# First full version of a hand-synchronised graph-attention layer: layer norm, score prologue, and a two-tile software pipeline across all five engines

A Trainium2 kernel in raw Bass, reviewed for correctness before it was run.

## The reference

~~~python
import numpy as np
import jax
import jax.numpy as jnp
def _softmax(x, axis=-1):
    return jax.nn.softmax(x, axis=axis)
def _gelu(x):
    return jax.nn.gelu(x, approximate=True)
def _silu(x):
    return jax.nn.silu(x)
def _sigmoid(x):
    return jax.nn.sigmoid(x)
def _layernorm(x, axis=-1, eps=1e-05):
    m = jnp.mean(x, axis=axis, keepdims=True)
    v = jnp.var(x, axis=axis, keepdims=True)
    return (x - m) / jnp.sqrt(v + eps)
def _scatter_add(tgt, idx, src, axis=0):
    return tgt.at[idx].add(src)
def _segment_sum(src, seg, n):
    return jax.ops.segment_sum(src, seg, n)
kernel_name = 'mk_adj_preln_d1_adj_r2_7c0a4e'
def setup_inputs(seed: int=0):
    np.random.seed(seed)
    _w = jnp.asarray
    def _rec_inputs():
        import jax
        import jax.numpy as jnp
        _gk = jax.random.key(seed)
        x = -0.0002928 + 1 * jax.random.normal(jax.random.fold_in(_gk, 1), (2048, 256), jnp.float32)
        _a = jax.random.bernoulli(jax.random.fold_in(_gk, 2), 0.00195312, (2048, 2048))
        _a = jnp.logical_or(_a, jnp.eye(2048, dtype=bool))
        _af = _a.astype(jnp.float32)
        _af = _af * jax.random.uniform(jax.random.fold_in(_gk, 3), (2048, 2048), jnp.float32, 0.05, 1000000000.0)
        adj = _af
        return (x, adj)
    x, adj = _rec_inputs()
    def _L0_gnn_setup():
        import jax, jax.numpy as jnp
        import numpy as np
        N_HEADS = 4
        N_HIDDEN = 256
        SLOPE = 0.01
        NEG = -1000000000.0
        key = jax.random.key(seed)
        k1, k2, k3, k4 = jax.random.split(key, 4)
        N, F_IN = (4096, 256)
        h = jax.random.normal(k1, (N, F_IN), dtype=jnp.float32)
        W = jax.random.normal(k2, (F_IN, N_HIDDEN * N_HEADS), dtype=jnp.float32) * 0.05
        a = jax.random.normal(k3, (N_HEADS, 2 * N_HIDDEN, 1), dtype=jnp.float32) * 0.05
        adj_mat = jnp.where(jax.random.uniform(k4, (N, N)) < 0.01, 0.0, NEG).astype(jnp.float32)
        return {'h': h, 'adj_mat': adj_mat, 'W': W, 'a': a}
    _L0_gnn_all = _L0_gnn_setup()
    _L0_gnn_in = {k: v for k, v in _L0_gnn_all.items() if k in ('W', 'a')}
    del _L0_gnn_all
    return {'x': x, 'adj': adj, 'L0_gnn_W': _L0_gnn_in['W'], 'L0_gnn_a': _L0_gnn_in['a']}
def reference(x, adj, L0_gnn_W, L0_gnn_a):
    import jax
    import jax.numpy as jnp
    def _L0_gnn_ref(h, adj_mat, W, a):
        import jax, jax.numpy as jnp
        import numpy as np
        N_HEADS = 4
        N_HIDDEN = 256
        SLOPE = 0.01
        NEG = -1000000000.0
        N = h.shape[0]
        ht = (h @ W).reshape(N, N_HEADS, N_HIDDEN).transpose(1, 0, 2)
        a_src = a[:, :N_HIDDEN, 0]
        a_dst = a[:, N_HIDDEN:, 0]
        src = jnp.einsum('hnd,hd->hn', ht, a_src)
        dst = jnp.einsum('hnd,hd->hn', ht, a_dst)
        e = jax.nn.leaky_relu(src[:, :, None] + dst[:, None, :], SLOPE) + adj_mat[None]
        att = jax.nn.softmax(e, axis=-1)
        h_prime = jnp.einsum('hij,hjd->hid', att, ht)
        return h_prime.mean(axis=0)
    h = jnp.maximum(_layernorm(x, axis=-1), 0.0)
    x = x + _L0_gnn_ref(h, adj, L0_gnn_W, L0_gnn_a)
    return x
_drawn_inputs = setup_inputs
def setup_inputs(seed=0):
    import zlib
    import numpy as np
    out = dict(_drawn_inputs(seed))
    spreads = {}
    factors = {}
    for name, (base, spread) in spreads.items():
        noise = np.random.default_rng([zlib.crc32(name.encode()), seed]).standard_normal(out[name].shape)
        drawn = base * np.exp(spread * noise) if base else spread * noise
        out[name] = jnp.asarray(drawn.astype(out[name].dtype))
    for name, factor in factors.items():
        out[name] = (out[name] * factor).astype(out[name].dtype)
    return out
~~~

## The kernel

A first version; none has passed the check yet.

The kernel computes pre-layer-norm, four-head graph attention over 2048 nodes and the residual in one launch, with every semaphore placed by hand. The leaky ReLU is split into a broadcast row term, a per-row ReLU term and the adjacency. The attention weights are transposed on the tensor engine and multiplied as scaled fp16 hi/lo pairs. To fit SBUF, the setup buffers share space with `wt`, `e` and `biased`, and the prologue overlaps the `dst_rows` copies with the first score rows so that the pipeline is already full when the tile loops begin.

~~~python
from contextlib import ExitStack
import concourse.bass as bass
from concourse import mybir
ALU = mybir.AluOpType
ACT = mybir.ActivationFunctionType
F32 = mybir.dt.float32
F16 = mybir.dt.float16
P = 128
EPS = 1e-5
FLT_MAX = 3.4028235e38
SLOPE = 0.01
H_SCALE = 2.0 ** 11
W_SCALE = 2.0 ** 14
def gat_layer(nc, x, adj, W, a, out):
    N, F = x.shape
    HEADS, D2, _ = a.shape
    D = D2 // 2
    TILES = N // P
    KC = F // P
    HALF = TILES // 2
    GROUPS = 2 * HEADS
    NH = HEADS * TILES
    LB = 4
    BATCHES = TILES // LB
    DBLK = N // 2 // 512
    MM_PER_GROUP = KC * TILES // GROUPS
    assert HEADS == 4 and KC == 2 and D == F and N == 2048
    HI_ON_DVE = (3, 7)
    ctx = ExitStack()
    with ctx:
        def sb(name, shape, dt):
            return ctx.enter_context(nc.sbuf_tensor(name, shape, dt))
        def sem(name):
            return ctx.enter_context(nc.semaphore(name))
        dst_rows = sb("dst_rows", [P, HEADS, N], F32)
        h_hi = sb("h_hi", [P, TILES, F], F16)
        h_lo = sb("h_lo", [P, TILES, F], F16)
        w_sb = sb("w_sb", [P, KC, HEADS * D], F32)
        src_col = sb("src_col", [P, NH], F32)
        adj_sb = sb("adj_sb", [P, 2, N], F32)
        biased = sb("biased", [P, 2, N], F32)
        e = sb("e", [P, HEADS, N], F32)
        wt = sb("wt", [P, 2, 2, TILES, HEADS * P], F16)
        u_sb = sb("u_sb", [P, KC, HEADS * P], F32)
        neg_max = sb("neg_max", [P, HEADS], F32)
        row_sum = sb("row_sum", [P, 2, HEADS], F32)
        row_inv = sb("row_inv", [P, 2, HEADS], F32)
        x_res = sb("x_res", [P, 2, F], F32)
        o_sb = sb("o_sb", [P, 2, F], F32)
        ident = sb("ident", [P, P], F32)
        mean_var = sb("mean_var", [P, TILES, 2], F32)
        stats = sb("stats", [P, TILES, 6], F32)
        var_eps = sb("var_eps", [P, TILES], F32)
        std = sb("std", [P, TILES], F32)
        rstd = sb("rstd", [P, TILES], F32)
        newton = sb("newton", [P, TILES], F32)
        wa = sb("wa", [P, KC, 2, HEADS], F32)
        wa_rep = biased[:, 1, 0:KC * HEADS * P].rearrange("p (k h m) -> p k h m", k=KC, h=HEADS)
        x_sb = wt[:, 0, 0, :, :].rearrange("p c m -> p (c m)").bitcast(F32).rearrange("p (t f) -> p t f", t=TILES)
        h_sb = wt[:, 0, 1, :, :].rearrange("p c m -> p (c m)").bitcast(F32).rearrange("p (t f) -> p t f", t=TILES)
        a_sb = wt[:, 1, 0, 0:TILES // 2, :].rearrange("p c m -> p (c m)").bitcast(F32).rearrange(
            "p (h s d) -> p h s d", h=HEADS, s=2)
        prod = wt[:, 1, 1, :, :].bitcast(F32)
        hT = e[:, 2:4, :]
        tp = ctx.enter_context(nc.psum_tensor("tp", [P, 2, HALF * P], F32))
        u_ps = ctx.enter_context(nc.psum_tensor("u_ps", [P, KC, HEADS * P], F32))
        f_ps = ctx.enter_context(nc.psum_tensor("f_ps", [P, HEADS, D], F32))
        pair = [u_ps[:, :, :].rearrange("p k m -> p (k m)"), f_ps[:, :, :].rearrange("p h d -> p (h d)")]
        src_ps = tp[:, 0, 0:NH]
        x_batch_in = [sem(f"x_batch_in{k}") for k in range(BATCHES)]
        w_in = sem("w_in")
        a_in = sem("a_in")
        adj_in = [sem(f"adj_in{u}") for u in range(2)]
        x_res_in = [sem(f"x_res_in{u}") for u in range(2)]
        out_written = [sem(f"out_written{u}") for u in range(2)]
        ident_zero = sem("ident_zero")
        ident_ready = sem("ident_ready")
        ln_step = sem("ln_step")
        var_ready = sem("var_ready")
        std_ready = sem("std_ready")
        z_ready = sem("z_ready")
        h_ready = sem("h_ready")
        hT_in_psum = sem("hT_in_psum")
        hT_ready = sem("hT_ready")
        h_split = sem("h_split")
        wa_done = sem("wa_done")
        wa_ready = sem("wa_ready")
        src_in_psum = sem("src_in_psum")
        src_ready = sem("src_ready")
        dst_in_psum = sem("dst_in_psum")
        dst_ready = sem("dst_ready")
        relu_done = sem("relu_done")
        biased_done = sem("biased_done")
        max_done = sem("max_done")
        exp_done = sem("exp_done")
        transposed = sem("transposed")
        hi_by_act = sem("hi_by_act")
        hi_by_dve = sem("hi_by_dve")
        lo_done = sem("lo_done")
        u_done = sem("u_done")
        u_copied = sem("u_copied")
        final_done = sem("final_done")
        inv_step = sem("inv_step")
        inv_done = sem("inv_done")
        acc_step = sem("acc_step")
        acc_done = sem("acc_done")
        block = ctx.enter_context(nc.Block())
        def wait(eng, s, count):
            if not (isinstance(count, int) and count <= 0):
                eng.wait_ge(s, count)
        x_t = x.rearrange("(t p) f -> p t f", p=P)
        @block.sync
        def _(sp):
            for k in range(BATCHES):
                sp.dma_start(x_sb[:, LB * k:LB * (k + 1), :], x_t[:, LB * k:LB * (k + 1), :]).then_inc(
                    x_batch_in[k], 16)
            def load_tile(t, u):
                wait(sp, biased_done, HEADS * (t - 1))
                sp.dma_start(adj_sb[:, u, :], adj[bass.ts(t, P), :]).then_inc(adj_in[u], 16)
                wait(sp, acc_done, t - 1)
                sp.dma_start(x_res[:, u, :], x[bass.ts(t, P), :]).then_inc(x_res_in[u], 16)
            def store_tile(t, u):
                sp.wait_ge(acc_done, t + 1)
                sp.dma_start(out[bass.ts(t, P), :], o_sb[:, u, :]).then_inc(out_written[u], 16)
            load_tile(0, 0)
            load_tile(1, 1)
            with sp.Fori(1, TILES // 2) as p:
                for u in range(2):
                    sp.wait_ge(biased_done, HEADS * (2 * p + u - 1))
                    sp.dma_start(adj_sb[:, u, :], adj[bass.ts(2 * p + u, P), :]).then_inc(adj_in[u], 16)
                    sp.wait_ge(acc_done, 2 * p + u - 1)
                    sp.dma_start(out[bass.ts(2 * p + u - 2, P), :], o_sb[:, u, :]).then_inc(out_written[u], 16)
                    sp.dma_start(x_res[:, u, :], x[bass.ts(2 * p + u, P), :]).then_inc(x_res_in[u], 16)
            store_tile(TILES - 2, 0)
            store_tile(TILES - 1, 1)
            for u in range(2):
                sp.wait_ge(out_written[u], 16 * (TILES // 2))
        @block.gpsimd
        def _(pool):
            nc.gpsimd.memset(ident[:, :], 0.0).then_inc(ident_zero, 1)
            pool.wait_ge(ident_zero, 1)
            nc.gpsimd.affine_select(out=ident[:, :], in_=ident[:, :], compare_op=ALU.not_equal, fill=1.0,
                                    base=0, pattern=[[-1, P]], channel_multiplier=1).then_inc(ident_ready, 1)
            def add_bias(n, h, u, p):
                if h == 0:
                    pool.wait_ge(adj_in[u], 16 * (p + 1))
                wait(pool, max_done, n - 1)
                nc.gpsimd.tensor_tensor(biased[:, h % 2, :], adj_sb[:, u, :], dst_rows[:, h, :],
                                        ALU.add).then_inc(biased_done, 1)
            for n in range(2 * HEADS):
                if n < HEADS:
                    pool.wait_ge(dst_ready, 2 * n + 2)
                if n == 1:
                    pool.wait_ge(dst_ready, 2 * HEADS)
                add_bias(n, n % HEADS, n // HEADS, 0)
            with pool.Fori(1, TILES // 2) as p:
                for u in range(2):
                    for h in range(HEADS):
                        add_bias(HEADS * (2 * p + u) + h, h, u, p)
        @block.tensor
        def _(pe):
            def transpose_group(t, g):
                h, half = g // 2, g % 2
                pe.wait_ge(exp_done, HEADS * t + h + 1)
                wait(pe, lo_done, GROUPS * t + g - 1)
                for b in range(HALF):
                    c = HALF * half + b
                    last = pe.transpose(tp[:, g % 2, b * P:(b + 1) * P], e[:, h, c * P:(c + 1) * P], ident[:, :])
                last.then_inc(transposed, 1)
            def weighted_sum(t, u, g):
                f, quarter = g // (GROUPS // KC), g % (GROUPS // KC)
                if g == 0:
                    pe.wait_ge(lo_done, GROUPS * t + GROUPS - 1)
                if g == 2:
                    pe.wait_ge(lo_done, GROUPS * t + GROUPS)
                if quarter == 0:
                    wait(pe, u_copied, KC * (t - 1) + f + 1)
                for c in range(MM_PER_GROUP * quarter, MM_PER_GROUP * (quarter + 1)):
                    hi = h_hi[:, c, f * P:(f + 1) * P]
                    lo = h_lo[:, c, f * P:(f + 1) * P]
                    pe.matmul(u_ps[:, f, :], hi, wt[:, u, 0, c, :], start=(c == 0), stop=False)
                    pe.matmul(u_ps[:, f, :], hi, wt[:, u, 1, c, :], start=False, stop=False)
                    last = pe.matmul(u_ps[:, f, :], lo, wt[:, u, 0, c, :], start=False, stop=(c == TILES - 1))
                if quarter == GROUPS // KC - 1:
                    last.then_inc(u_done, 1)
            def final_products(t):
                pe.wait_ge(u_copied, KC * (t + 1))
                wait(pe, acc_done, t)
                for h in range(HEADS):
                    for k in range(KC):
                        last = pe.matmul(f_ps[:, h, :], u_sb[:, k, h * P:(h + 1) * P], w_sb[:, k, h * D:(h + 1) * D],
                                         start=(k == 0), stop=(k == KC - 1))
                last.then_inc(final_done, 1)
            def step(t, u, transposes=True, sums=True, finals=True):
                for g in range(GROUPS):
                    if transposes:
                        transpose_group(t, g)
                    if sums:
                        weighted_sum(t - 1, 1 - u, g)
                    if finals and g == 1:
                        final_products(t - 2)
            pe.wait_ge(ident_ready, 1)
            for k in range(BATCHES):
                pe.wait_ge(h_ready, k + 1)
                wait(pe, hT_ready, k - 1)
                for f in range(KC):
                    for b in range(LB):
                        at = (f * LB + b) * P
                        last = pe.transpose(pair[k % 2][:, at:at + P], h_sb[:, LB * k + b, f * P:(f + 1) * P],
                                            ident[:, :])
                last.then_inc(hT_in_psum, 1)
            pe.wait_ge(hT_ready, BATCHES)
            pe.wait_ge(wa_ready, 1)
            for t in range(TILES):
                for k in range(KC):
                    last = pe.matmul(src_ps[:, HEADS * t:HEADS * (t + 1)], hT[:, k, t * P:(t + 1) * P],
                                     wa[:, k, 0, :], start=(k == 0), stop=(k == KC - 1))
            last.then_inc(src_in_psum, 1)
            for r in range(2 * HEADS):
                h, half = r // 2, r % 2
                wait(pe, dst_ready, r - 1)
                for b in range(DBLK):
                    j = (half * DBLK + b) * 512
                    for k in range(KC):
                        last = pe.matmul(pair[r % 2][:, b * 512:(b + 1) * 512], wa_rep[:, k, h, :],
                                         hT[:, k, j:j + 512], start=(k == 0), stop=(k == KC - 1))
                last.then_inc(dst_in_psum, 1)
            pe.wait_ge(h_split, 1)
            pe.wait_ge(dst_ready, 2 * HEADS)
            step(0, 0, sums=False, finals=False)
            step(1, 1, finals=False)
            with pe.Fori(1, TILES // 2) as p:
                for u in range(2):
                    step(2 * p + u, u)
            step(TILES, 0, transposes=False)
            step(TILES + 1, 1, transposes=False, sums=False)
        @block.scalar
        def _(act):
            act.dma_start(w_sb[:, :, :], W.rearrange("(k p) n -> p k n", p=P)).then_inc(w_in, 16)
            act.dma_start(a_sb.rearrange("p h s d -> p (h s d)"), a.rearrange("h d o -> o (h d)").to_broadcast(
                [P, HEADS * 2 * D])).then_inc(a_in, 16)
            act.wait_ge(var_ready, 1)
            nc.scalar.activation(std[:, :], var_eps[:, :], ACT.Sqrt).then_inc(std_ready, 1)
            for k in range(BATCHES):
                act.wait_ge(z_ready, k + 1)
                nc.scalar.activation(h_sb[:, LB * k:LB * (k + 1), :], x_sb[:, LB * k:LB * (k + 1), :],
                                     ACT.Relu).then_inc(h_ready, 1)
                act.wait_ge(hT_in_psum, k + 1)
                nc.scalar.copy(hT[:, :, 512 * k:512 * (k + 1)],
                               pair[k % 2].rearrange("p (f j) -> p f j", f=KC)).then_inc(hT_ready, 1)
            def relu(n, h):
                if isinstance(n, int) and n < HEADS:
                    act.wait_ge(dst_ready, 2 * h + 2)
                    if n == 0:
                        act.wait_ge(src_ready, 1)
                    if n == 2:
                        act.wait_ge(dst_ready, 2 * HEADS)
                wait(act, transposed, 2 * (n - HEADS) + 2)
                nc.scalar.activation(e[:, h, :], dst_rows[:, h, :], ACT.Relu, bias=src_col[:, bass.ds(n, 1)],
                                     scale=(1 - SLOPE) / SLOPE).then_inc(relu_done, 1)
            def exp(n, h, u, t):
                act.wait_ge(max_done, n + 1)
                if h == 0:
                    wait(act, inv_done, t)
                nc.scalar.activation(e[:, h, :], e[:, h, :], ACT.Exp, bias=neg_max[:, h:h + 1], scale=-1.0,
                                     accum_out=row_sum[:, u, h:h + 1]).then_inc(exp_done, 1)
            def split_hi(t, u, g):
                h, half = g // 2, g % 2
                act.wait_ge(transposed, GROUPS * t + g + 1)
                if g == 0:
                    wait(act, u_done, KC * (t - 1))
                nc.scalar.activation(wt[:, u, 0, HALF * half:HALF * (half + 1), h * P:(h + 1) * P],
                                     tp[:, g % 2, :].rearrange("p (c i) -> p c i", c=HALF),
                                     ACT.Copy, scale=W_SCALE).then_inc(hi_by_act, 1)
            def copy_u(t, f):
                act.wait_ge(u_done, KC * t + f + 1)
                wait(act, final_done, t)
                nc.scalar.copy(u_sb[:, f, :], u_ps[:, f, :]).then_inc(u_copied, 1)
            def slot(t, u, h):
                if 2 * h not in HI_ON_DVE:
                    split_hi(t, u, 2 * h)
                static = isinstance(t, int)
                if h == 0 and not (static and t < 2):
                    copy_u(t - 2, 1)
                if h == 2 and not (static and t < 1):
                    copy_u(t - 1, 0)
                h1, h3 = (h + 1) % HEADS, (h + 3) % HEADS
                n = HEADS * t + h
                if not (static and n + 1 >= NH):
                    exp(n + 1, h1, u if h1 else 1 - u, t)
                if 2 * h + 1 not in HI_ON_DVE:
                    split_hi(t, u, 2 * h + 1)
                if not (static and n + 3 >= NH):
                    relu(n + 3, h3)
            relu(0, 0)
            relu(1, 1)
            exp(0, 0, 0, 0)
            relu(2, 2)
            for t in range(2):
                for h in range(HEADS):
                    slot(t, t, h)
            with act.Fori(1, TILES // 2 - 1) as p:
                for u in range(2):
                    for h in range(HEADS):
                        slot(2 * p + u, u, h)
            for t in range(TILES - 2, TILES):
                for h in range(HEADS):
                    slot(t, t % 2, h)
            copy_u(TILES - 2, 1)
            copy_u(TILES - 1, 0)
            copy_u(TILES - 1, 1)
        @block.vector
        def _(dve):
            steps = [0]
            def link(ins):
                steps[0] += 1
                ins.then_inc(ln_step, 1)
                dve.wait_ge(ln_step, steps[0])
            for k in range(BATCHES):
                dve.wait_ge(x_batch_in[k], 16)
                for t in range(LB * k, LB * (k + 1)):
                    last = nc.vector.bn_stats(stats[:, t, :], x_sb[:, t, :])
            link(last)
            for t in range(TILES):
                last = nc.vector.bn_aggr(mean_var[:, t, :], stats[:, t, :])
            link(last)
            nc.vector.tensor_scalar(var_eps[:, :], mean_var[:, :, 1], EPS, None, ALU.add).then_inc(var_ready, 1)
            dve.wait_ge(w_in, 16)
            dve.wait_ge(a_in, 16)
            for k in range(KC):
                for s in range(2):
                    for h in range(HEADS):
                        last = nc.vector.tensor_tensor_reduce(
                            prod[:, (2 * k + s) * HEADS + h, :], w_sb[:, k, h * D:(h + 1) * D], a_sb[:, h, s, :], 1.0, 0.0, ALU.mult, ALU.add,
                            wa[:, k, s, h:h + 1])
            last.then_inc(wa_done, 1)
            dve.wait_ge(std_ready, 1)
            link(nc.vector.reciprocal(rstd[:, :], std[:, :]))
            link(nc.vector.tensor_tensor(newton[:, :], rstd[:, :], rstd[:, :], ALU.mult))
            link(nc.vector.tensor_tensor(newton[:, :], newton[:, :], var_eps[:, :], ALU.mult))
            link(nc.vector.tensor_scalar(newton[:, :], newton[:, :], -0.5, 1.5, ALU.mult, ALU.add))
            link(nc.vector.tensor_tensor(rstd[:, :], rstd[:, :], newton[:, :], ALU.mult))
            for k in range(BATCHES):
                for t in range(LB * k, LB * (k + 1)):
                    last = nc.vector.tensor_scalar(x_sb[:, t, :], x_sb[:, t, :], mean_var[:, t, 0:1],
                                                   rstd[:, t:t + 1], ALU.subtract, ALU.mult)
                last.then_inc(z_ready, 1)
            dve.wait_ge(wa_done, 1)
            nc.vector.tensor_copy(wa_rep[:, :, :, :].rearrange("p k h m -> p (k h) m") if False else
                                  wa_rep[:, :, :, :],
                                  wa[:, :, 1, :].unsqueeze(3).to_broadcast([P, KC, HEADS, P])).then_inc(wa_ready, 1)
            def copy_dst(r):
                h, half = r // 2, r % 2
                dve.wait_ge(dst_in_psum, r + 1)
                nc.vector.tensor_scalar(dst_rows[:, h, half * (N // 2):(half + 1) * (N // 2)], pair[r % 2], SLOPE,
                                        None, ALU.mult).then_inc(dst_ready, 1)
            def wait_scores(n):
                dve.wait_ge(relu_done, n + 1)
                dve.wait_ge(biased_done, n + 1)
                wait(dve, exp_done, n - HEADS + 1)
            def scores(h):
                nc.vector.tensor_tensor_reduce(e[:, h, :], e[:, h, :], biased[:, h % 2, :], -1.0, FLT_MAX, ALU.add,
                                               ALU.min, neg_max[:, h:h + 1]).then_inc(max_done, 1)
            dve.wait_ge(src_in_psum, 1)
            nc.vector.tensor_scalar(src_col[:, :], src_ps, 1 - SLOPE, None, ALU.mult).then_inc(src_ready, 1)
            copy_dst(0)
            copy_dst(1)
            dve.wait_ge(h_ready, BATCHES)
            link(nc.vector.tensor_scalar(h_hi[:, :, :], h_sb[:, :, :], H_SCALE, None, ALU.mult))
            copy_dst(2)
            copy_dst(3)
            nc.vector.scalar_tensor_tensor(
                h_lo[:, :, :].rearrange("p t f -> p (t f)"), h_sb[:, :, :].rearrange("p t f -> p (t f)"), H_SCALE,
                h_hi[:, :, :].rearrange("p t f -> p (t f)"), ALU.mult, ALU.subtract).then_inc(h_split, 1)
            wait_scores(0)
            scores(0)
            copy_dst(4)
            copy_dst(5)
            wait_scores(1)
            scores(1)
            copy_dst(6)
            copy_dst(7)
            def act_his(g):
                return sum(1 for k in range(g + 1) if k not in HI_ON_DVE)
            def split(t, u, g):
                h, half = g // 2, g % 2
                hi = wt[:, u, 0, HALF * half:HALF * (half + 1), h * P:(h + 1) * P]
                lo = wt[:, u, 1, HALF * half:HALF * (half + 1), h * P:(h + 1) * P]
                group = tp[:, g % 2, :].rearrange("p (c i) -> p c i", c=HALF)
                if g == 0:
                    wait(dve, u_done, KC * (t - 1))
                if g in HI_ON_DVE:
                    dve.wait_ge(transposed, GROUPS * t + g + 1)
                    nc.vector.tensor_scalar(hi, group, W_SCALE, None, ALU.mult).then_inc(hi_by_dve, 1)
                    dve.wait_ge(hi_by_dve, len(HI_ON_DVE) * t + HI_ON_DVE.index(g) + 1)
                else:
                    dve.wait_ge(hi_by_act, act_his(GROUPS - 1) * t + act_his(g))
                nc.vector.scalar_tensor_tensor(lo, group, W_SCALE, hi, ALU.mult, ALU.subtract).then_inc(lo_done, 1)
            def invert_sums(t, u):
                dve.wait_ge(exp_done, HEADS * (t + 1))
                wait(dve, acc_done, t - 1)
                nc.vector.tensor_scalar(row_inv[:, u, :], row_sum[:, u, :], HEADS * H_SCALE * W_SCALE, None,
                                        ALU.mult).then_inc(inv_step, 1)
                dve.wait_ge(inv_step, t + 1)
                nc.vector.reciprocal(row_inv[:, u, :], row_inv[:, u, :]).then_inc(inv_done, 1)
            def output(t, u, p):
                dve.wait_ge(final_done, t + 1)
                dve.wait_ge(inv_done, t + 1)
                dve.wait_ge(x_res_in[u], 16 * (p + 1))
                wait(dve, out_written[u], 16 * p)
                for h in range(HEADS):
                    last = nc.vector.scalar_tensor_tensor(
                        o_sb[:, u, :], f_ps[:, h, :], row_inv[:, u, h:h + 1], x_res[:, u, :] if h == 0 else o_sb[:, u, :],
                        ALU.mult, ALU.add)
                    if h < HEADS - 1:
                        last.then_inc(acc_step, 1)
                        dve.wait_ge(acc_step, (HEADS - 1) * t + h + 1)
                last.then_inc(acc_done, 1)
            def slot(t, u, p, h):
                static = isinstance(t, int)
                n = HEADS * t + h
                more = not (static and n + 2 >= NH)
                h2 = (h + 2) % HEADS
                if more:
                    wait_scores(n + 2)
                split(t, u, 2 * h)
                if more:
                    scores(h2)
                split(t, u, 2 * h + 1)
                if h == 0 and not (static and t < 1):
                    invert_sums(t - 1, 1 - u)
                if h == 1 and not (static and t < 2):
                    output(t - 2, u, p - 1)
            for t in range(2):
                for h in range(HEADS):
                    slot(t, t, 0, h)
            with dve.Fori(1, TILES // 2 - 1) as p:
                for u in range(2):
                    for h in range(HEADS):
                        slot(2 * p + u, u, p, h)
            for t in range(TILES - 2, TILES):
                for h in range(HEADS):
                    slot(t, t % 2, t // 2, h)
            invert_sums(TILES - 1, 1)
            output(TILES - 2, 0, TILES // 2 - 1)
            output(TILES - 1, 1, TILES // 2 - 1)
_INS = ['x', 'adj', 'L0_gnn_W', 'L0_gnn_a']
def kernel(**inputs):
    import numpy as _np
    import concourse.bacc as _bacc
    from concourse import mybir as _mybir
    from concourse.bass_utils import run_bass_kernel_spmd as _run
    nc = _bacc.Bacc("TRN2", target_bir_lowering=False, num_devices=1)
    arrays, args = {}, []
    for name in _INS:
        arr = _np.ascontiguousarray(inputs[name])
        arrays[f"in_{name}_dram"] = arr
        args.append(nc.dram_tensor(f"in_{name}_dram", arr.shape, _mybir.dt.from_np(arr.dtype), kind="ExternalInput").ap())
    out = nc.dram_tensor("out_dram", inputs['x'].shape, _mybir.dt.float32, kind="ExternalOutput").ap()
    gat_layer(nc, *args, out)
    r = _run(nc, [arrays], core_ids=[0])
    return r.results[0]["out_dram"]
~~~

## The check

The check is the build for the chip, then a run in the instruction-level simulator with its race detector on. The run must end, and the outputs must be finite and agree with the reference within bounds. The ways it can end:

A. it passes
B. a data race: two accesses to the same memory (SBUF, PSUM or DRAM) that nothing orders, a PSUM bank conflict among them
C. a semaphore race: a wait that different increments can meet, or an increment or clear that is not ordered with a wait and can change what the wait sees
D. deadlock or hang: instructions wait on each other for ever, whether the build finds the cycle, the simulator stops, or the run times out
E. NaN or inf turns up in an output or on the way
F. wrong values: finite, but they differ from the reference by more than the check allows
G. a read of memory that was never written or still holds another tile's data, or an access out of bounds
H. the build refuses the kernel: no space, an operand or instruction that the hardware rules do not allow, or a check of the builder such as low-precision accumulation
I. the chip stops the program with an error

## The review, before the run

**Space.** SBUF comes to about 194 KiB per partition, the largest parts being `wt` 64, `dst_rows` 32 and `e` 32. That is below the roughly 208 KiB usable. PSUM is exactly 8 banks: `tp` 4, `u_ps` 2, `f_ps` 2. The bitcast views match in size.

**Layer norm and weight products.** Each same-engine read-after-write on VectorE goes through `link` or through ACT's `std_ready`. `prod` uses 16 separate slots. `wa` is complete before `wa_rep` because of `wa_done`. Safe.

**hT and PSUM `pair`.** `wait(pe, hT_ready, k - 1)` and `wait(pe, dst_ready, r - 1)` each protect a buffer reused two steps later. Safe.

**Aliases.** `hT` is `e[:, 2:4, :]`, and `relu(2, 2)` waits for `dst_ready` 8 before overwriting it. `h_sb` is protected by `h_split`. `wa_rep` lies in `biased[:, 1, ...]`, and the tensor engine reads it until round r = 7. Pool therefore has `if n == 1: pool.wait_ge(dst_ready, 2 * HEADS)`. That wait is needed for safety, so its place in the order deserves tracing.

**Prologue with numbers.** Only `copy_dst` increments `dst_ready`, by one per call, and VectorE makes all eight calls.

1. VectorE runs `copy_dst` 0 to 3, so `dst_ready` = 4. Pool needs 2 for n = 0 and writes `biased[:, 0]`, so `biased_done` = 1.
2. `relu(0, 0)` and `relu(1, 1)` need 2 and 4, so `relu_done` = 2. `scores(0)` runs and `max_done` = 1.
3. `copy_dst(4)` and `copy_dst(5)` run, so `dst_ready` = 6.
4. VectorE reaches `wait_scores(1)`, whose `dve.wait_ge(biased_done, n + 1)` needs `biased_done` >= 2.
5. The second `biased_done` comes from `add_bias(1, ...)`, which sits behind Pool's wait for `dst_ready` >= 8.
6. Increments 7 and 8 come from `copy_dst(6)` and `copy_dst(7)`, which stand after `scores(1)` in VectorE's program.

VectorE waits on Pool, and Pool waits on later VectorE instructions. The Trainium skill's TensorE page says that VectorE's queue is strict FIFO, so the later copies cannot pass the wait. No other engine supplies the missing counts:

- ScalarE finishes `exp(0)` and stops in `relu(2, 2)`, at `dst_ready` 8.
- The tensor engine completes rounds 6 and 7, then stops at `pe.wait_ge(dst_ready, 2 * HEADS)`.
- SP waits on `biased_done` or `acc_done`.

The cycle does not depend on timing or data. This is the place that deserves the least trust. Moving `copy_dst(6)` and `copy_dst(7)` before `wait_scores(1)` would break the cycle, because they need only `dst_ready` 5 and 6 through the tensor engine.

**Could something fail sooner?** In the code that runs before the stall, every cross-engine read has a wait. ACT, VectorE and the tensor engine use different banks or are ordered. No semaphore has two incrementing engines. `src_ps` is fully written before it is read, and `start=(k == 0)` groups do not interleave within a bank. No operand form looks illegal: each VectorE instruction has at most one PSUM input, and matmul outputs stay within 512 columns.

**Steady state, if it were reached.**
- `adj_in`, `x_res_in` and `out_written` are per slot, and each next increment is ordered after the previous wait. Each final store count is 8 × 16 = 128.
- `u_copied` follows the order (0,0), (0,1), (1,0), which matches both of its waits.
- `inv_done` >= t protects `row_sum` two tiles back.

**Numerics.** The omitted `SLOPE * src` is constant per row and cancels in the softmax. `neg_max` equals the stored minimum, so the largest entry gives exp(0) = 1 even at 1e9. Scaled weights peak at 16384, and scaled h is below 32768, so both fit fp16. `row_inv` removes all the scales and the head count.

Chances: A 2%, B 3%, C 1%, D 90%, E 0.5%, F 1%, G 0.5%, H 1.5%, I 0.5%.

Forecast: D.

## The result

The version deadlocked.

~~~text
DeadlockException: Deadlock detected!
simulate(): machine quiescent with 22 timeline(s) still parked — deadlock:
  core 0 I-1197: parked on SemWait { wait: SyncWait { sync_type: semaphore, id: 127, ant_name: Some("dst_ready"), wait_mode: sem_ge_imm, wait_value: Some(8), wait_reg: None }, receive_overhead_ns: 8 }
  core 0 I-1199: parked on DeviceAcquire { device: Engine { engine: Activation, component: WAIT_STAGE }, role: OTHER, parts: DeviceParts { mask: 65535, mode: 0 } }
  core 0 I-1201: parked on DeviceAcquire { device: Engine { engine: Activation, component: WAIT_STAGE }, role: OTHER, parts: DeviceParts { mask: 65535, mode: 0 } }
  core 0 I-1203: parked on DeviceAcquire { device: Engine { engine: Activation, component: WAIT_STAGE }, role: OTHER, parts: DeviceParts { mask: 65535, mode: 0 } }
  core 0 I-1205: parked on DeviceAcquire { device: Engine { engine: Activation, component: WAIT_STAGE }, role: OTHER, parts: DeviceParts { mask: 65535, mode: 0 } }
  core 0 I-1207: parked on DeviceAcquire { device: Engine { engine: Activation, component: WAIT_STAGE }, role: OTHER, parts: DeviceParts { mask: 65535, mode: 0 } }
  core 0 I-1209: parked on DeviceAcquire { device: Engine { engine: Activation, component: WAIT_STAGE }, role: OTHER, parts: DeviceParts { mask: 65535, mode: 0 } }
  core 0 I-1211: parked on DeviceAcquire { device: Engine { engine: Activation, component: WAIT_STAGE }, role: OTHER, parts: DeviceParts { mask: 65535, mode: 0 } }
  core 0 I-1213: parked on DeviceAcquire { device: Engine { engine: Activation, component: WAIT_STAGE }, role: OTHER, parts: DeviceParts { mask: 65535, mode: 0 } }
  core 0 I-1215: parked on DeviceAcquire { device: Engine { engine: Activation, component: ISSUE_QUEUE }, role: OTHER, parts: DeviceParts { mask: 65535, mode: 0 } }
  core 0 I-139: parked on SemWait { wait: SyncWait { sync_type: semaphore, id: 127, ant_name: Some("dst_ready"), wait_mode: sem_ge_imm, wait_value: Some(8), wait_reg: None }, receive_overhead_ns: 35 }
  core 0 I-141: parked on DeviceAcquire { device: Engine { engine: Pool, component: WAIT_STAGE }, role: OTHER, parts: DeviceParts { mask: 65535, mode: 0 } }
  core 0 I-1665: parked on SemWait { wait: SyncWait { sync_type: semaphore, id: 129, ant_name: Some("biased_done"), wait_mode: sem_ge_imm, wait_value: Some(2), wait_reg: None }, receive_overhead_ns: 7 }
  core 0 I-1667: parked on DeviceAcquire { device: Engine { engine: DVE, component: WAIT_STAGE }, role: OTHER, parts: DeviceParts { mask: 65535, mode: 0 } }
[cut]
~~~

## The repair

A later version passed the same check. Against the failing version:

~~~diff
--- before.py
+++ after.py
@@ -376,10 +376,10 @@
             scores(0)
             copy_dst(4)
             copy_dst(5)
+            copy_dst(6)
+            copy_dst(7)
             wait_scores(1)
             scores(1)
-            copy_dst(6)
-            copy_dst(7)
             def act_his(g):
                 return sum(1 for k in range(g + 1) if k not in HI_ON_DVE)
             def split(t, u, g):
~~~

## Why

**Code order.** The prologue of the vector block ends in this order:

- `scores(0)`, `copy_dst(4)`, `copy_dst(5)`;
- `wait_scores(1)`, `scores(1)`;
- `copy_dst(6)`, `copy_dst(7)`.

Each `copy_dst` call ends in `.then_inc(dst_ready, 1)`, and nothing else increments that semaphore. When VectorE reaches `wait_scores(1)`, six copies stand behind it and two still stand ahead, so `dst_ready` cannot exceed 6.

Pool's first loop handles n = 0 and then n = 1. For n = 0 it needs `dst_ready` 2, then `add_bias` raises `biased_done` to 1. For n = 1 it passes `2 * n + 2` = 4 and meets `if n == 1:` with `pool.wait_ge(dst_ready, 2 * HEADS)`, which is 8. The `add_bias` that would make `biased_done` 2 follows that wait.

**The cycle.** VectorE, in `dve.wait_ge(biased_done, n + 1)` with n = 1, needs 2. Pool owns that increment and waits for `dst_ready` 8. VectorE owns the missing increments 7 and 8, and they lie behind its own wait.

The tool shows both halves. I-1665 is parked on `biased_done` with `wait_value: Some(2)`, and the next parked line is a DVE wait stage. I-139 is parked on `dst_ready` with `Some(8)`, followed by a Pool line. Pool's n = 3 pass also waits for 8, but `biased_done` is still below 2, so the parked wait is the one at n = 1.

I-1197 also waits for `dst_ready` 8, and the lines after it name the Activation engine. By code order it is `relu(2, 2)`: the next ScalarE wait for 8 is in `relu(3, 3)`, which follows an `exp` that needs `max_done` 2. ScalarE is a victim, because `relu_done` is already 2 and VectorE does not need `relu(2, 2)` yet. The `WAIT_STAGE` and `ISSUE_QUEUE` lines are instructions queued behind the three waits.

**The repair.** It moves `copy_dst(6)` and `copy_dst(7)` ahead of `wait_scores(1)`. Their own waits depend only on the tensor engine: rounds r = 6 and r = 7 pass `wait(pe, dst_ready, r - 1)` at 5 and 6, which the first six copies supply. `dst_ready` then reaches 8 with only Pool's first bias row written, Pool writes its second bias row, `biased_done` reaches 2, and `scores(1)` runs. ScalarE is released by the same count.

This is a cure, not a silenced check. Both waits for 8 stay. Pool's is needed because `wa_rep` is a view of `biased[:, 1, ...]` that the matmuls read through r = 7. ScalarE's is needed because `hT` is `e[:, 2:4, :]`. Lowering Pool's wait to the 4 that its operands need would break the cycle but let Pool overwrite weights that rounds 4 to 7 may still have to read (not run).

The two moved lines are the whole diff, so nothing in it is unrelated. The later version passed the same check.

**Not settled.** The list is cut: 22 timelines are announced and 14 are printed. The tensor engine and SP do not appear. By the code they stand at `pe.wait_ge(dst_ready, 2 * HEADS)` and at `biased_done` 4. Whether the move costs any time is not shown.

## On a chip

A chip would hang too: the cycle is in program order and semaphore counts, not in a rule of the simulator, and the Trainium skill's page on debugging hangs lists an unsatisfiable set of semaphore waits as a cause of kernel hangs. No chip run is shown; this rests on the code and that page.

## The review in hindsight

The review was right, and it named the repair that later passed. The deciding step was to ask where the two missing increments stand: "Increments 7 and 8 come from `copy_dst(6)` and `copy_dst(7)`, which stand after `scores(1)` in VectorE's program." It got there by treating Pool's wait as needed for the alias and then tracing its place in the order, instead of stopping at the finding that the guard is correct.

Its counts match the tool: VectorE at `biased_done` 2, and Pool and ScalarE at `dst_ready` 8.

One small looseness: "SP waits on `biased_done` or `acc_done`". Both `load_tile` calls skip their waits because the counts are zero or negative, so SP's first real wait is `HEADS * (2 * p + u - 1)` with p = 1 and u = 0, which is `biased_done` 4. That does not change the cycle.

## What to carry to other kernels

When a guard is raised to protect an aliased buffer, find the instruction that makes its last count and check that the engine owning it does not first wait for something behind the guard. A guard can be right about memory and still close a cycle. In a hand-ordered prologue, write down each semaphore's value at each wait, engine by engine. If the missing increments lie later in the waiter's own program, see whether they can move ahead of the wait, checking what they read and what they overwrite, and leave the guard at its full count.
